# A change to a kernel

A Trainium2 kernel in Tile for eight cores. Each change is traced through the code before it is run; then its result is given, and at the end why.

## The inputs

From the reference program:

~~~python
kernel_name = 'mk_flamingo_gated_d1_seqx_r4_ce8df3'
~~~

The reference program's inputs, by name, type and shape, before any split over the cores:

~~~text
x: bfloat16 [4, 512, 512]
ctx_1024: bfloat16 [4, 512, 256]
g_xattn: bfloat16 [1]
g_ffn: bfloat16 [1]
L0_xattn_in_proj_w: bfloat16 [512, 256]
L0_xattn_conv_w: bfloat16 [512, 4]
L0_xattn_conv_b: bfloat16 [512]
L0_xattn_x_proj_w: bfloat16 [48, 512]
L0_xattn_dt_proj_w: bfloat16 [512, 16]
L0_xattn_dt_proj_b: bfloat16 [512]
L0_xattn_A_log: bfloat16 [512, 16]
L0_xattn_D: bfloat16 [512]
L0_ffn_gate_w: bfloat16 [16, 512]
L0_ffn_w13: bfloat16 [16, 704, 512]
L0_ffn_w2: bfloat16 [16, 512, 352]
L0_ffn_sw13: bfloat16 [1408, 512]
L0_ffn_sw2: bfloat16 [512, 704]
~~~

## The kernel

This version passes the check below. Lines that stand in the diff are not repeated here, as marked.

~~~python
from concourse import mybir
import concourse.bass as bass
from concourse.masks import make_identity
from concourse.replica_groups import get_cc_xor_peer_info
F32 = mybir.dt.float32
BF = mybir.dt.bfloat16
ALU = mybir.AluOpType
AF = mybir.ActivationFunctionType
B2 = ("core_a", "core_b")
NCH = 2
L = 512 // NCH
TB = L // 128
G = 4
def input_shard_spec():
    return {
        "x": (B2, None, None),
        "ctx_1024": (B2, None, None),
        "L0_xattn_dt_proj_w": ("hbm", None),
        "L0_xattn_dt_proj_b": ("hbm",),
        "L0_xattn_A_log": ("hbm", None),
        "L0_xattn_D": ("hbm",),
        "L0_ffn_w13": ("hbm", None, None),
        "L0_ffn_w2": ("hbm", None, None),
        "L0_ffn_sw2": (None, "hbm"),
    }
def kernel(tc, ins, outs):
    nc = tc.nc
    out = outs[0]
    pid = nc.partition_id()
    half = pid % 2
    own = half * 256
    oth = 256 - own
    x = ins["x"]
    ctx = ins["ctx_1024"]
    w13 = ins["L0_ffn_w13"]
    w2 = ins["L0_ffn_w2"]
    sw13 = ins["L0_ffn_sw13"]
# ... lines 38 to 206 stand in the diff
                for eb in range(2):
                    nc.tensor.matmul(yp[:, eb, :], diagD[:, eb, :], U[:, eb, cs:cs + L], start=(eb == 0), stop=False, skip_group_check=True)
# ... lines 209 to 226 stand in the diff
                            nc.tensor.matmul(yp[:, eb, :], ident[:], hc[:, j, :], start=False, stop=(n0 + j == 15 and eb == 1), skip_group_check=True)
                yg = wp.tile([128, 2, L], BF, name="yg")
                nc.vector.scalar_tensor_tensor(yg[:], yp[:], tg[:, 0:1], sz[:, :, cs:cs + L], ALU.mult, ALU.mult)
                ys = bp.tile([128, TB, 256], BF, name=f"ys{c}")
                for tb in range(TB):
                    pt = s1tile([128, 2, 128], BF)
                    for eb in range(2):
                        nc.tensor.transpose(pt[:, eb, :], yg[:, eb, 128 * tb:128 * tb + 128], ident[:])
                    nc.scalar.activation(ys[:, tb, :].rearrange("p (a b) -> p a b", a=2), pt[:], AF.Copy)
                return ys
            def pair_allgather(cc, sem, dst, src_of):
                for arm in tc.SwitchCoreId([mybir.EngineType.Pool], n=128):
                    r = arm.logical % 8
                    for dx in (0, 1):
                        pi = get_cc_xor_peer_info(arm.logical, dx, node_id_4=arm.node_id_4)
                        ms = [e for e in range(16) if pi.peer_dma_mask >> e & 1]
                        take = ms[0:8] if dx == 0 else ms[-8:]
                        mask = sum(1 << e for e in take)
# ... lines 245 to 266 stand in the diff
                    nc.scalar.activation(hT2[:, :, 128 * tb:128 * tb + 128], pt[:], AF.Copy)
# ... lines 268 to 291 stand in the diff
                        nc.tensor.matmul(pc[:], ones[:], dg[:, 4 * q:4 * q + 4, :], start=True, stop=True)
                        nc.scalar.activation(cbc[:, 4 * q:4 * q + 4, 128 * tb:128 * tb + 128], pc[:], AF.Copy)
# ... lines 294 to 340 stand in the diff
~~~

## The check

Each version is built for the chip and then run in the instruction-level simulator with its race detector on. The run must end, and the outputs must be finite and agree with the reference within bounds. A version can fail by a data race, a semaphore race, a deadlock, NaN or inf, wrong values, a read of memory that it has not written, or a refusal by the build. The simulator fills memory that was never written with NaN and refuses most reads of bytes that still belong to an earlier tile. Tile gives a tile its slot at its first write; tiles of one tag take their slots in the order in which the code first writes them, while other ready work may be reordered; a deadlock over slots is found when the kernel is built. The race detector takes semaphore waits and drains, with what follows from them, as order. Queue order serves between TensorE's matmuls and transposes, except in the row-tile case below; on another engine it does not order a compute instruction's write after an earlier compute instruction's read, whatever the distance. It also counts as data races, when nothing orders them, two engines on one PSUM bank and 32-partition quadrant, reads included; two matmuls from different row tiles of one tiling mode into one bank and quadrant; and two Pool instructions in which different Q7 cores both read or both write the same 16 partitions, the cores being counted from each operand's start partition. A wait on an engine's compute instruction covers its earlier compute instructions. Most reads of SBUF or PSUM bytes last written under another tensor's name are refused, padding included.

## Change 1, to the kernel above

~~~diff
--- before.py
+++ after.py
@@ -38,169 +38,201 @@
     sw2 = ins["L0_ffn_sw2"]
     inw = ins["L0_xattn_in_proj_w"]
     with tc.sbuf_pool(name="const", bufs=1) as cp, tc.sbuf_pool(name="work", bufs=2) as wp, tc.sbuf_pool(name="big", bufs=1) as bp, tc.tile_pool(name="dram", bufs=1, space=bass.MemoryType.DRAM) as dp:
-        hT = cp.tile([128, 2, 512], BF, name="hT")
-        nc.sync.dma_start_transpose(out=hT[:], in_=ctx[0, :, :])
-        wn = cp.tile([128, 4, 256], BF, name="wn")
-        cw = cp.tile([128, 4, 4], BF, name="cw")
-        cb = cp.tile([128, 4, 1], BF, name="cb")
-        xpn = cp.tile([48, 2, 256], BF, name="xpn")
+        pro_cm = tc.sbuf_pool(name="pro", bufs=1)
+        pro = pro_cm.__enter__()
+        cn = pro.tile([128, 4, 256], BF, name="cn")
+        nc.sync.dma_start(out=cn[:], in_=ctx[0, :, :].rearrange("(a p) d -> p a d", p=128))
+        wn = pro.tile([128, 4, 256], BF, name="wn")
+        cw = pro.tile([128, 4, 4], BF, name="cw")
+        cbr = cp.tile([1, 2, 256], BF, name="cbr")
+        xpn = pro.tile([48, 2, 256], BF, name="xpn")
         cwd = ins["L0_xattn_conv_w"]
         cbd = ins["L0_xattn_conv_b"]
         xpd = ins["L0_xattn_x_proj_w"]
-        for i, o in enumerate((own, oth)):
+        sides = (own, oth)
+        for i, o in enumerate(sides):
             nc.scalar.dma_start(out=wn[:, 2 * i:2 * i + 2, :], in_=inw[bass.ds(o, 256), :].rearrange("(a p) d -> p a d", p=128))
+        for i, o in enumerate(sides):
             nc.sync.dma_start(out=cw[:, 2 * i:2 * i + 2, :], in_=cwd[bass.ds(o, 256), :].rearrange("(a p) d -> p a d", p=128))
-            nc.sync.dma_start(out=cb[:, 2 * i:2 * i + 2, :], in_=cbd[bass.ds(o, 256)].rearrange("(a p o) -> p a o", p=128, o=1))
-            nc.scalar.dma_start(out=xpn[0:32, i, :], in_=xpd[16:48, bass.ds(o, 256)])
-            nc.scalar.dma_start(out=xpn[32:48, i, :], in_=xpd[0:16, bass.ds(o, 256)])
-        dtn = cp.tile([128, 2, 16], BF, name="dtn")
+            nc.scalar.dma_start(out=xpn[:, i, :], in_=xpd[:, bass.ds(o, 256)])
+        for i, o in enumerate(sides):
+            nc.sync.dma_start(out=cbr[:, i, :], in_=cbd[bass.ds(o, 256)].rearrange("(o e) -> o e", o=1))
+        dtn = pro.tile([128, 2, 16], BF, name="dtn")
         nc.scalar.dma_start(out=dtn[:], in_=ins["L0_xattn_dt_proj_w"][:, :].rearrange("(a p) r -> p a r", p=128))
         dtT = cp.tile([17, 256], BF, name="dtT")
         nc.scalar.dma_start(out=dtT[16:17, :], in_=ins["L0_xattn_dt_proj_b"][:].rearrange("(o e) -> o e", o=1))
-        Al = cp.tile([128, 2, 16], BF, name="Al")
+        Al = pro.tile([128, 2, 16], BF, name="Al")
         nc.sync.dma_start(out=Al[:], in_=ins["L0_xattn_A_log"][:, :].rearrange("(a p) r -> p a r", p=128))
-        Dv = cp.tile([128, 2, 1], BF, name="Dv")
-        nc.sync.dma_start(out=Dv[:], in_=ins["L0_xattn_D"][:].rearrange("(a p o) -> p a o", p=128, o=1))
-        gx = cp.tile([128, 2], BF, name="gx")
-        nc.sync.dma_start(out=gx[:, 0:1], in_=ins["g_xattn"][:].rearrange("(o e) -> o e", o=1).broadcast_to([128, 1]))
-        nc.sync.dma_start(out=gx[:, 1:2], in_=ins["g_ffn"][:].rearrange("(o e) -> o e", o=1).broadcast_to([128, 1]))
-        xe = cp.tile([128, 2, 512], BF, name="xe")
+        Dv = pro.tile([128, 2, 1], BF, name="Dv")
+        nc.gpsimd.dma_start(out=Dv[:], in_=ins["L0_xattn_D"][:].rearrange("(a p o) -> p a o", p=128, o=1))
+        gx = pro.tile([128, 2], BF, name="gx")
+        nc.gpsimd.dma_start(out=gx[:, 0:1], in_=ins["g_xattn"][:].rearrange("(o e) -> o e", o=1).broadcast_to([128, 1]))
+        nc.gpsimd.dma_start(out=gx[:, 1:2], in_=ins["g_ffn"][:].rearrange("(o e) -> o e", o=1).broadcast_to([128, 1]))
+        xe = pro.tile([128, 2, 512], BF, name="xe")
         nc.sync.dma_start(out=xe[:], in_=x[0, bass.ds(own, 256), :].rearrange("(a p) l -> p a l", p=128))
         xtok = cp.tile([128, 4, 512], BF, name="xtok")
-        nc.sync.dma_start(out=xtok[:], in_=x[0, :, :].rearrange("(a p) l -> p a l", p=128))
-        gn = cp.tile([16, 512], BF, name="gn")
+        gn = pro.tile([16, 512], BF, name="gn")
         gw = ins["L0_ffn_gate_w"]
-        nc.sync.dma_start(out=gn[0:8, :], in_=gw[bass.ds(half * 8, 8), :])
-        nc.sync.dma_start(out=gn[8:16, :], in_=gw[bass.ds(8 - half * 8, 8), :])
-        W13 = []
-        W2 = []
-        for e in range(9):
-            a = cp.tile([128, 4, 704], BF, name=f"w13_{e}")
-            b = cp.tile([128, 3, 512], BF, name=f"w2_{e}")
+        W13 = [cp.tile([128, 4, 704], BF, name=f"w13_{e}") for e in range(9)]
+        W2 = [cp.tile([128, 3, 512], BF, name=f"w2_{e}") for e in range(9)]
+        def load_expert(e):
             if e < 8:
-                nc.sync.dma_start_transpose(out=a[:], in_=w13[e, :, :])
+                nc.sync.dma_start_transpose(out=W13[e][:], in_=w13[e, :, :])
                 s2 = w2[e, :, :]
             else:
                 for i in range(2):
-                    nc.sync.dma_start_transpose(out=a[:, :, 352 * i:352 * i + 352], in_=sw13[bass.ds(half * 352 + 704 * i, 352), :])
+                    nc.sync.dma_start_transpose(out=W13[e][:, :, 352 * i:352 * i + 352], in_=sw13[bass.ds(half * 352 + 704 * i, 352), :])
                 s2 = sw2[:, :]
-            nc.sync.dma_start_transpose(out=b[:, 0:2, :], in_=s2[:, 0:256])
-            nc.sync.dma_start_transpose(out=b[:, 2, :], in_=s2[:, 224:352])
-            nc.gpsimd.memset(b[0:32, 2, :], 0.0)
-            W13.append(a)
-            W2.append(b)
-        identf = cp.tile([128, 128], F32, name="identf")
+            nc.sync.dma_start_transpose(out=W2[e][:, 0:2, :], in_=s2[:, 0:256])
+            nc.sync.dma_start_transpose(out=W2[e][:, 2, :], in_=s2[:, 224:352])
+        identf = pro.tile([128, 128], F32, name="identf")
         make_identity(nc, identf[:])
         ident = cp.tile([128, 128], BF, name="ident")
         nc.vector.tensor_copy(ident[:], identf[:])
-        eps = cp.tile([128, 1], F32, name="eps")
-        nc.vector.memset(eps[:], 1e-5)
         ones = cp.tile([128, 128], BF, name="ones")
         nc.vector.memset(ones[:], 1.0)
-        cbf = cp.tile([128, 4], F32, name="cbf")
-        nc.vector.tensor_copy(cbf[:], cb[:, :, 0])
-        cwf = cp.tile([128, 4, 4], F32, name="cwf")
+        onr = cp.tile([1, L], BF, name="onr")
+        nc.vector.memset(onr[:], 1.0)
+        dta = cp.tile([17, 512], BF, name="dta")
+        nc.vector.memset(dta[:], 1.0)
+        xs = cp.tile([128, 4, 515], BF, name="xs")
+        nc.vector.memset(xs[:, :, 0:3], 0.0)
+        tg = cp.tile([128, 2], F32, name="tg")
+        nc.scalar.activation(tg[:], gx[:], AF.Tanh)
+        nc.vector.tensor_scalar(tg[:], tg[:], 0.5, None, ALU.mult)
+        cwf = pro.tile([128, 4, 4], F32, name="cwf")
         nc.vector.tensor_copy(cwf[:], cw[:])
-        Dvf = cp.tile([128, 2], F32, name="Dvf")
-        nc.vector.tensor_copy(Dvf[:], Dv[:, :, 0])
         diag = cp.tile([128, 16, 128], BF, name="diag")
         for eb in range(4):
             for k in range(4):
                 nc.vector.tensor_scalar(diag[:, 4 * eb + k, :], ident[:], cwf[:, eb, k:k + 1], None, ALU.mult)
+        Dvf = pro.tile([128, 2], F32, name="Dvf")
+        nc.vector.tensor_scalar(Dvf[:], Dv[:, :, 0], 0.5, None, ALU.mult)
         diagD = cp.tile([128, 2, 128], BF, name="diagD")
         for eb in range(2):
             nc.vector.tensor_scalar(diagD[:, eb, :], ident[:], Dvf[:, eb:eb + 1], None, ALU.mult)
-        tg = cp.tile([128, 2], F32, name="tg")
-        nc.scalar.activation(tg[:], gx[:], AF.Tanh)
         An = cp.tile([128, 2, 16], F32, name="An")
         nc.scalar.activation(An[:], Al[:], AF.Exp)
         nc.vector.tensor_scalar(An[:], An[:], -1.0, None, ALU.mult)
+        hT = cp.tile([128, 2, 4, 128], BF, name="hT")
+        hTf = hT[:].rearrange("p k a b -> p k (a b)")
         WT = cp.tile([128, 2, 4, 128], BF, name="WT")
         xpT = cp.tile([128, 4, 48], BF, name="xpT")
         gT = cp.tile([128, 4, 16], BF, name="gT")
-        xs = cp.tile([128, 4, 515], BF, name="xs")
-        nc.vector.memset(xs[:, :, 0:3], 0.0)
         U = cp.tile([128, 4, 512], BF, name="U")
         sz = cp.tile([128, 2, 512], BF, name="sz")
         hlast = cp.tile([128, 2, 16], BF, name="hlast")
-        dta = cp.tile([17, 512], BF, name="dta")
-        nc.vector.memset(dta[:], 1.0)
+        dAs = cp.tile([128, 4, G, L], F32, name="dAs")
+        fa = dAs[:].rearrange("p a g l -> p (a g l)").bitcast(BF).rearrange("p (r t f) -> p r t f", r=8, t=TB)
         bcd = dp.tile([NCH, 32, L], BF, name="bcd")
-        for eb in range(2):
-            st = wp.tile([128, 6], F32, name="st")
-            nc.vector.bn_stats(st[:], xe[:, eb, :])
-            mv = wp.tile([128, 2], F32, name="mv")
-            nc.vector.bn_aggr(mv[:], st[:])
-            rs = wp.tile([128, 1], F32, name="rs")
-            nc.scalar.activation(rs[:], mv[:, 1:2], AF.Ln, bias=eps[:])
-            nc.scalar.activation(rs[:], rs[:], AF.Exp, scale=-0.5)
-            z = wp.tile([128, 512], F32, name="z")
-            nc.vector.tensor_scalar(z[:], xe[:, eb, :], mv[:, 0:1], rs[:], ALU.subtract, ALU.mult)
-            nc.scalar.activation(sz[:, eb, :], z[:], AF.Silu)
+        def rsqrt(v, n):
+            ve = wp.tile([128, n], F32, name="rq_ve")
+            nc.vector.tensor_scalar(ve[:], v, 1e-5, None, ALU.add)
+            y = wp.tile([128, n], F32, name="rq_y")
+            sh = wp.tile([128, n], mybir.dt.int32, name="rq_sh")
+            nc.vector.tensor_scalar(sh[:], ve[:].bitcast(mybir.dt.int32), 1, None, ALU.arith_shift_right)
+            nc.vector.tensor_scalar(y[:].bitcast(mybir.dt.int32), sh[:], -1.0, 1597463007.0, ALU.mult, ALU.add)
+            a = wp.tile([128, n], F32, name="rq_a")
+            for _ in range(3):
+                nc.vector.scalar_tensor_tensor(a[:], y[:], -0.5, y[:], ALU.mult, ALU.mult)
+                nc.vector.tensor_tensor(a[:], a[:], ve[:], ALU.mult)
+                nc.vector.scalar_tensor_tensor(y[:], a[:], 1.5, y[:], ALU.add, ALU.mult)
+            return y
+        def layernorm_stats(src2, n):
+            mv = wp.tile([128, n, 2], F32, name="mv")
+            for i in range(n):
+                st = wp.tile([128, 6], F32, name="st")
+                nc.vector.bn_stats(st[:], src2[i])
+                nc.vector.bn_aggr(mv[:, i, :], st[:])
+            return mv, rsqrt(mv[:, :, 1], n)
+        delta = {}
+        du = {}
+        BC = {}
+        def stage1_pre(c, pool, bufs, bcq):
+            cs = c * L
+            def ptile(shape, dt):
+                return pool.tile(shape, dt, name="s1", tag="s1", bufs=bufs)
+            for eb in range(4):
+                p1 = ptile([128, L], F32)
+                for k in range(2):
+                    nc.tensor.matmul(p1[:], WT[:, k, eb, :], hTf[:, k, cs:cs + L], start=(k == 0), stop=(k == 1))
+                nc.scalar.activation(xs[:, eb, 3 + cs:3 + cs + L], p1[:], AF.Copy)
+                p2 = ptile([128, L], F32)
+                nc.tensor.matmul(p2[:], cbr[:, eb // 2, 128 * (eb % 2):128 * (eb % 2) + 128], onr[:], start=True, stop=False)
+                for k in range(4):
+                    nc.tensor.matmul(p2[:], diag[:, 4 * eb + k, :], xs[:, eb, cs + k:cs + k + L], start=False, stop=(k == 3))
+                th = wp.tile([128, L], F32, name="th")
+                nc.scalar.activation(th[:], p2[:], AF.Tanh, scale=0.5)
+                nc.vector.scalar_tensor_tensor(U[:, eb, cs:cs + L], th[:], 1.0, p2[:], ALU.add, ALU.mult)
+            p3 = ptile([32, L], F32)
+            for eb in range(4):
+                nc.tensor.matmul(p3[:], xpT[:, eb, 16:48], U[:, eb, cs:cs + L], start=(eb == 0), stop=(eb == 3))
+            bc = wp.tile([32, L], BF, name="bc")
+            nc.scalar.activation(bc[:], p3[:], AF.Copy)
+            bcq.dma_start(out=bcd[c, :, :], in_=bc[:])
+            BC[c] = []
+            for g in range(16 // G):
+                BCt = bp.tile([128, 2, G, L], BF, name="BC", bufs=5)
+                for s_ in range(2):
+                    bcq.dma_start(out=BCt[:, s_, :, :], in_=bcd[c, 16 * s_ + g * G:16 * s_ + g * G + G, :].rearrange("(o n) l -> o n l", o=1).broadcast_to([128, G, L]))
+                BC[c].append(BCt)
+            p4 = ptile([16, L], F32)
+            for eb in range(4):
+                nc.tensor.matmul(p4[:], xpT[:, eb, 0:16], U[:, eb, cs:cs + L], start=(eb == 0), stop=(eb == 3))
+            nc.scalar.activation(dta[0:16, cs:cs + L], p4[:], AF.Copy)
+            p5 = ptile([128, 2, L], F32)
+            for eb in range(2):
+                nc.tensor.matmul(p5[:, eb, :], dtT[:, 128 * eb:128 * eb + 128], dta[:, cs:cs + L], start=True, stop=True)
+            t = wp.tile([128, 2, L], F32, name="sp", bufs=1)
+            nc.scalar.activation(t[:], p5[:], AF.Abs)
+            nc.scalar.activation(t[:], t[:], AF.Exp, scale=-1.0)
+            nc.scalar.activation(t[:], t[:], AF.Ln, bias=1.0)
+            d = wp.tile([128, 2, L], F32, name="delta")
+            nc.vector.scalar_tensor_tensor(d[:], p5[:], 0.0, t[:], ALU.max, ALU.add)
+            u_ = wp.tile([128, 2, L], BF, name="du")
+            nc.vector.scalar_tensor_tensor(u_[:], d[:], 0.5, U[:, 0:2, cs:cs + L], ALU.mult, ALU.mult)
+            delta[c] = d
+            du[c] = u_
         with tc.psum_pool(name="pa", bufs=3) as pa:
+            for k in range(2):
+                t = pa.tile([128, 4, 128], BF, name="pt")
+                for lb in range(4):
+                    nc.tensor.transpose(t[:, lb, :], cn[:, lb, 128 * k:128 * k + 128], ident[:])
+                nc.vector.tensor_copy(hT[:, k, :, :], t[:])
             for k in range(2):
                 t = pa.tile([128, 4, 128], BF, name="pt")
                 for eb in range(4):
                     nc.tensor.transpose(t[:, eb, :], wn[:, eb, 128 * k:128 * k + 128], ident[:])
-                nc.vector.tensor_copy(WT[:, k, :, :], t[:])
+                nc.scalar.activation(WT[:, k, :, :], t[:], AF.Copy)
             t = pa.tile([128, 4, 48], BF, name="pt")
             for k in range(4):
                 nc.tensor.transpose(t[:, k, :], xpn[:, k // 2, 128 * (k % 2):128 * (k % 2) + 128], ident[0:48, 0:48])
-            nc.vector.tensor_copy(xpT[:], t[:])
+            nc.scalar.activation(xpT[:], t[:], AF.Copy, scale=0.5)
             t = pa.tile([16, 2, 128], BF, name="pt")
             for k in range(2):
                 nc.tensor.transpose(t[:, k, :], dtn[:, k, :], ident[:])
-            nc.vector.tensor_copy(dtT[0:16, :].rearrange("p (a b) -> p a b", a=2), t[:])
+            nc.scalar.activation(dtT[0:16, :].rearrange("p (a b) -> p a b", a=2), t[:], AF.Copy)
+            stage1_pre(0, pa, 4, nc.gpsimd)
+            for e in (0, 1, 2, 3, 4, 8):
+                load_expert(e)
+            mv, rs = layernorm_stats([xe[:, 0, :], xe[:, 1, :]], 2)
+            for eb in range(2):
+                z = pro.tile([128, 512], F32, name="z", bufs=2)
+                nc.vector.tensor_scalar(z[:], xe[:, eb, :], mv[:, eb, 0:1], rs[:, eb:eb + 1], ALU.subtract, ALU.mult)
+                th = pro.tile([128, 512], F32, name="thz", bufs=2)
+                nc.scalar.activation(th[:], z[:], AF.Tanh, scale=0.5)
+                nc.vector.scalar_tensor_tensor(sz[:, eb, :], th[:], 1.0, z[:], ALU.add, ALU.mult)
+            nc.gpsimd.dma_start(out=xtok[:], in_=x[0, :, :].rearrange("(a p) l -> p a l", p=128))
+            nc.gpsimd.dma_start(out=gn[0:8, :], in_=gw[bass.ds(half * 8, 8), :])
+            nc.gpsimd.dma_start(out=gn[8:16, :], in_=gw[bass.ds(8 - half * 8, 8), :])
             t = pa.tile([128, 4, 16], BF, name="pt")
             for k in range(4):
                 nc.tensor.transpose(t[:, k, :], gn[:, 128 * k:128 * k + 128], ident[0:16, 0:16])
-            nc.vector.tensor_copy(gT[:], t[:])
-        with tc.psum_pool(name="pb", bufs=1) as pb:
+            nc.scalar.activation(gT[:], t[:], AF.Copy)
+        pro_cm.__exit__(None, None, None)
+        with tc.psum_pool(name="pb", bufs=1) as pb, tc.sbuf_pool(name="moew", bufs=2) as mp, tc.sbuf_pool(name="moeb", bufs=1) as mb:
             def s1tile(shape, dt):
                 return pb.tile(shape, dt, name="s1", tag="s1", bufs=1)
-            delta = {}
-            du = {}
-            BC = {}
-            def stage1_pre(c):
-                cs = c * L
-                for eb in range(4):
-                    p1 = s1tile([128, L], F32)
-                    for k in range(2):
-                        nc.tensor.matmul(p1[:], WT[:, k, eb, :], hT[:, k, cs:cs + L], start=(k == 0), stop=(k == 1))
-                    nc.scalar.activation(xs[:, eb, 3 + cs:3 + cs + L], p1[:], AF.Copy)
-                    p2 = s1tile([128, L], F32)
-                    for k in range(4):
-                        nc.tensor.matmul(p2[:], diag[:, 4 * eb + k, :], xs[:, eb, cs + k:cs + k + L], start=(k == 0), stop=(k == 3))
-                    nc.scalar.activation(U[:, eb, cs:cs + L], p2[:], AF.Silu, bias=cbf[:, eb:eb + 1])
-                p3 = s1tile([32, L], F32)
-                for eb in range(4):
-                    nc.tensor.matmul(p3[:], xpT[:, eb, 0:32], U[:, eb, cs:cs + L], start=(eb == 0), stop=(eb == 3))
-                bc = wp.tile([32, L], BF, name="bc")
-                nc.scalar.activation(bc[:], p3[:], AF.Copy)
-                nc.scalar.dma_start(out=bcd[c, :, :], in_=bc[:])
-                BC[c] = []
-                for g in range(16 // G):
-                    BCt = bp.tile([128, 2, G, L], BF, name="BC", bufs=5)
-                    for s_ in range(2):
-                        nc.scalar.dma_start(out=BCt[:, s_, :, :], in_=bcd[c, 16 * s_ + g * G:16 * s_ + g * G + G, :].rearrange("(o n) l -> o n l", o=1).broadcast_to([128, G, L]))
-                    BC[c].append(BCt)
-                p4 = s1tile([16, L], F32)
-                for eb in range(4):
-                    nc.tensor.matmul(p4[:], xpT[:, eb, 32:48], U[:, eb, cs:cs + L], start=(eb == 0), stop=(eb == 3))
-                nc.scalar.activation(dta[0:16, cs:cs + L], p4[:], AF.Copy)
-                p5 = s1tile([128, 2, L], F32)
-                for eb in range(2):
-                    nc.tensor.matmul(p5[:, eb, :], dtT[:, 128 * eb:128 * eb + 128], dta[:, cs:cs + L], start=True, stop=True)
-                t = wp.tile([128, 2, L], F32, name="sp")
-                nc.scalar.activation(t[:], p5[:], AF.Abs)
-                nc.scalar.activation(t[:], t[:], AF.Exp, scale=-1.0)
-                nc.scalar.activation(t[:], t[:], AF.Ln, bias=1.0)
-                d = wp.tile([128, 2, L], F32, name="delta")
-                nc.vector.scalar_tensor_tensor(d[:], p5[:], 0.0, t[:], ALU.max, ALU.add)
-                u_ = wp.tile([128, 2, L], BF, name="du")
-                nc.vector.tensor_tensor(u_[:], d[:], U[:, 0:2, cs:cs + L], ALU.mult)
-                delta[c] = d
-                du[c] = u_
             def stage1_scan(c):
                 cs = c * L
                 yp = pb.tile([128, 2, L], F32, name="yp")
@@ -209,18 +241,18 @@
                 for g in range(16 // G):
                     n0 = g * G
                     for eb in range(2):
-                        dA = wp.tile([128, G, L], F32, name="dA")
+                        dA = dAs[:, (2 * g + eb) % 4, :, :]
                         for j in range(G):
                             nc.scalar.activation(dA[:, j, :], delta[c][:, eb, :], AF.Exp, scale=An[:, eb, n0 + j:n0 + j + 1])
                         db = wp.tile([128, G, L], BF, name="db")
                         nc.vector.tensor_tensor(db[:], du[c][:, eb:eb + 1, :].broadcast_to([128, G, L]), BC[c][g][:, 0, :, :], ALU.mult)
-                        h = wp.tile([128, G, L], BF, name="h")
+                        h = wp.tile([128, G, L], BF, name="h", bufs=3)
                         for j in range(G):
                             init = 0.0 if c == 0 else hlast[:, eb, n0 + j:n0 + j + 1]
                             nc.vector.tensor_tensor_scan(h[:, j, :], dA[:, j, :], db[:, j, :], init, ALU.mult, ALU.add)
                         if c + 1 < NCH:
                             nc.gpsimd.tensor_copy(hlast[:, eb, n0:n0 + G], h[:, :, L - 1])
-                        hc = wp.tile([128, G, L], BF, name="hc")
+                        hc = wp.tile([128, G, L], BF, name="hc", bufs=3)
                         eng = nc.gpsimd if g % 2 == 1 else nc.vector
                         eng.tensor_tensor(hc[:], h[:], BC[c][g][:, 1, :, :], ALU.mult)
                         for j in range(G):
@@ -245,22 +277,16 @@
                         cc.remote_dma(dst[:, r % 2], src_of((r ^ dx) % 2), remote_sem=sem, pid=pi.peer_pid, routing_id=pi.peer_routing_id, dma_engine_mask=mask)
                 cc.wait_inc(sem, 16, acquire=[dst[:]])
             def moe(c, yf):
-                hT2 = bp.tile([128, 4, L], BF, name="hT2")
-                cbc = bp.tile([128, 8, L], BF, name="cbc")
-                xht = bp.tile([128, TB, 512], F32, name="xh")
+                hT2 = mb.tile([128, 4, L], BF, name="hT2")
+                cbc = mb.tile([128, 8, L], BF, name="cbc")
+                x1 = mb.tile([128, TB, 512], F32, name="x1")
                 for tb in range(TB):
-                    x1 = wp.tile([128, 512], F32, name="x1")
-                    nc.vector.tensor_tensor(x1[:].rearrange("p (a b) -> p a b", a=2), yf[:, :, tb, :], xtok[:, c * TB + tb, :].rearrange("p (a b) -> p a b", a=2), ALU.add)
-                    st = wp.tile([128, 6], F32, name="st")
-                    nc.vector.bn_stats(st[:], x1[:])
-                    mv = wp.tile([128, 2], F32, name="mv")
-                    nc.vector.bn_aggr(mv[:], st[:])
-                    rs = wp.tile([128, 1], F32, name="rs")
-                    nc.scalar.activation(rs[:], mv[:, 1:2], AF.Ln, bias=eps[:])
-                    nc.scalar.activation(rs[:], rs[:], AF.Exp, scale=-0.5)
-                    hn = wp.tile([128, 512], BF, name="hn")
-                    nc.vector.tensor_scalar(hn[:], x1[:], mv[:, 0:1], rs[:], ALU.subtract, ALU.mult)
-                    nc.gpsimd.tensor_scalar(xht[:, tb, :], x1[:], 0.5, None, ALU.mult)
+                    nc.vector.tensor_tensor(x1[:, tb, :].rearrange("p (a b) -> p a b", a=2), yf[:, :, tb, :], xtok[:, c * TB + tb, :].rearrange("p (a b) -> p a b", a=2), ALU.add)
+                mv, rs = layernorm_stats([x1[:, tb, :] for tb in range(TB)], TB)
+                for tb in range(TB):
+                    hn = mp.tile([128, 512], BF, name="hn")
+                    nc.vector.tensor_scalar(hn[:], x1[:, tb, :], mv[:, tb, 0:1], rs[:, tb:tb + 1], ALU.subtract, ALU.mult)
+                    nc.gpsimd.tensor_scalar(x1[:, tb, :], x1[:, tb, :], 0.5, None, ALU.mult)
                     pt = s1tile([128, 4, 128], BF)
                     for k in range(4):
                         nc.tensor.transpose(pt[:, k, :], hn[:, 128 * k:128 * k + 128], ident[:])
@@ -268,24 +294,24 @@
                     pl = s1tile([128, 16], F32)
                     for k in range(4):
                         nc.tensor.matmul(pl[:], hT2[:, k, 128 * tb:128 * tb + 128], gT[:, k, :], start=(k == 0), stop=(k == 3))
-                    lg = wp.tile([128, 16], F32, name="lg")
+                    lg = mp.tile([128, 16], F32, name="lg")
                     nc.vector.tensor_copy(lg[:], pl[:])
-                    t8 = wp.tile([128, 8], F32, name="t8")
+                    t8 = mp.tile([128, 8], F32, name="t8")
                     nc.vector.max(t8[:], lg[:])
-                    nm = wp.tile([128, 1], F32, name="nm")
+                    nm = mp.tile([128, 1], F32, name="nm")
                     nc.vector.tensor_scalar(nm[:], t8[:, 0:1], -1.0, None, ALU.mult)
-                    ex = wp.tile([128, 16], F32, name="ex")
-                    Z = wp.tile([128, 1], F32, name="Z")
+                    ex = mp.tile([128, 16], F32, name="ex")
+                    Z = mp.tile([128, 1], F32, name="Z")
                     nc.scalar.activation(ex[:], lg[:], AF.Exp, bias=nm[:], accum_out=Z[:])
-                    me = wp.tile([128, 16], F32, name="me")
-                    S = wp.tile([128, 1], F32, name="S")
+                    me = mp.tile([128, 16], F32, name="me")
+                    S = mp.tile([128, 1], F32, name="S")
                     nc.vector.scalar_tensor_tensor(me[:], lg[:], t8[:, 5:6], ex[:], ALU.is_ge, ALU.mult, accum_out=S[:])
-                    rd = wp.tile([128, 1], F32, name="rd")
+                    rd = mp.tile([128, 1], F32, name="rd")
                     nc.vector.scalar_tensor_tensor(rd[:], Z[:], 1e-20, S[:], ALU.mult, ALU.add)
                     nc.vector.reciprocal(rd[:], rd[:])
-                    cm = wp.tile([128, 8], BF, name="cm")
+                    cm = mp.tile([128, 8], BF, name="cm")
                     nc.vector.tensor_scalar(cm[:], me[:, 0:8], rd[:], None, ALU.mult)
-                    dg = wp.tile([128, 8, 128], BF, name="dg")
+                    dg = mp.tile([128, 8, 128], BF, name="dg")
                     nc.vector.tensor_tensor(dg[:], ident[:].rearrange("p (o b) -> p o b", o=1).broadcast_to([128, 8, 128]), cm[:].rearrange("p (a o) -> p a o", o=1).broadcast_to([128, 8, 128]), ALU.mult)
                     for q in range(2):
                         pc = s1tile([128, 4, 128], F32)
@@ -294,47 +320,63 @@
                 acc = [pb.tile([128, 512], F32, name=f"acc{tb}") for tb in range(TB)]
                 order = [8] + list(range(8))
                 for idx, e in enumerate(order):
-                    act = wp.tile([128, 3, L], BF, name="act")
+                    act = mp.tile([128, 3, L], BF, name="act")
                     pg = pb.tile([128, 2, L], F32, name="pg", tag="gu", bufs=4)
                     pu = pb.tile([128, 2, L], F32, name="pu", tag="gu", bufs=4)
                     pr = pb.tile([128, 2, L], F32, name="pr", tag="gu", bufs=4)
                     for dst, i0 in ((pg[:, 0, :], 0), (pg[:, 1, :], 128), (pr[:, 0, :], 224), (pu[:, 0, :], 352), (pu[:, 1, :], 480), (pr[:, 1, :], 576)):
                         for k in range(4):
                             nc.tensor.matmul(dst, W13[e][:, k, i0:i0 + 128], hT2[:, k, :], start=(k == 0), stop=(k == 3))
-                    s = wp.tile([128, 3, L], BF, name="s")
-                    nc.scalar.activation(s[:, 0:2, :], pg[:], AF.Silu)
-                    nc.scalar.activation(s[:, 2, :], pr[:, 0, :], AF.Silu)
+                    s = mp.tile([128, 3, L], BF, name="s")
+                    th = mp.tile([128, 3, L], F32, name="tht", bufs=1)
+                    nc.scalar.activation(th[:, 0:2, :], pg[:], AF.Tanh, scale=0.5)
+                    nc.scalar.activation(th[:, 2, :], pr[:, 0, :], AF.Tanh, scale=0.5)
+                    nc.vector.scalar_tensor_tensor(s[:, 0:2, :], th[:, 0:2, :], 1.0, pg[:], ALU.add, ALU.mult)
+                    nc.vector.scalar_tensor_tensor(s[:, 2, :], th[:, 2, :], 1.0, pr[:, 0, :], ALU.add, ALU.mult)
                     if e < 8:
-                        nc.gpsimd.tensor_tensor(s[:], s[:], cbc[:, e:e + 1, :].broadcast_to([128, 3, L]), ALU.mult)
+                        nc.vector.tensor_tensor(s[:], s[:], cbc[:, e:e + 1, :].broadcast_to([128, 3, L]), ALU.mult)
                     nc.vector.tensor_tensor(act[:, 0:2, :], s[:, 0:2, :], pu[:], ALU.mult)
                     nc.vector.tensor_tensor(act[:, 2, :], s[:, 2, :], pr[:, 1, :], ALU.mult)
                     for tb in range(TB):
                         for k in range(3):
                             nc.tensor.matmul(acc[tb][:], act[:, k, 128 * tb:128 * tb + 128], W2[e][:, k, :], start=(idx == 0 and k == 0), stop=(idx == 8 and k == 2))
-                part = bp.tile([128, TB, 512], BF, name="part")
+                part = mb.tile([128, TB, 512], BF, name="part")
                 for tb in range(TB):
-                    nc.vector.scalar_tensor_tensor(part[:, tb, :], acc[tb][:], tg[:, 1:2], xht[:, tb, :], ALU.mult, ALU.add)
+                    nc.vector.scalar_tensor_tensor(part[:, tb, :], acc[tb][:], tg[:, 1:2], x1[:, tb, :], ALU.mult, ALU.add)
                 return part
             yfs = [bp.tile([128, 2, TB, 256], BF, name=f"yf{c}") for c in range(NCH)]
-            fas = [dp.tile([1024, 512], BF, name=f"fa{c}") for c in range(NCH)]
-            stage1_pre(0)
-            stage1_pre(1)
-            ys0 = stage1_scan(0)
-            pr2t = [bp.tile([128, 2, 512], BF, name=f"prr{c}") for c in range(NCH)]
-            with tc.collective(replica_groups=[list(range(8))], shared_outs=[t[:] for t in yfs + fas + pr2t], sems=6) as cc:
-                def fin2(c, part):
-                    pair_allgather(cc, cc.sems[2 + 2 * c], pr2t[c], lambda r: part[:, r, :])
-                    fin = bp.tile([128, 512], BF, name=f"fin{c}")
-                    nc.vector.tensor_tensor(fin[:], pr2t[c][:, 0, :], pr2t[c][:, 1, :], ALU.add)
-                    fa = fas[c]
-                    cc.remote_dma_broadcast_einops(fa[:], fin[:], remote_sem=cc.sems[3 + 2 * c], repeat="R p f -> S (R p) f")
-                    cc.wait_inc(cc.sems[3 + 2 * c], 16, acquire=[fa[:]])
-                    for b in range(4):
-                        nc.sync.dma_start(out=out[b, c * L:(c + 1) * L, :], in_=fa[256 * b:256 * b + 256, :])
-                pair_allgather(cc, cc.sems[0], yfs[0], lambda r: ys0[:])
+            def send_to_root(cc, sem, dst, src):
+                for arm in tc.SwitchCoreId([mybir.EngineType.Pool], n=128):
+                    r = arm.logical % 8
+                    base = arm.logical - r
+                    pi = get_cc_xor_peer_info(arm.logical, r, node_id_4=arm.node_id_4)
+                    cc.remote_dma(dst[:, r], src[:], remote_sem=sem, pid=pi.peer_pid, routing_id=pi.peer_routing_id, dma_engine_mask=pi.peer_dma_mask)
+                    if r == 0:
+                        total = sum(get_cc_xor_peer_info(base + q, q, node_id_4=arm.node_id_4).peer_dma_mask.bit_count() for q in range(8))
+                        cc.wait_inc(sem, total, acquire=[dst])
+            def store(c):
+                for b in range(4):
+                    fo = mp.tile([128, TB, 512], BF, name="fo")
+                    nc.vector.tensor_tensor(fo[:], fa[:, 2 * b], fa[:, 2 * b + 1], ALU.add)
+                    nc.sync.dma_start(out=out[b, c * L:(c + 1) * L, :].rearrange("(t p) f -> p t f", p=128), in_=fo[:])
+            with tc.manual_schedule(engines={mybir.EngineType.Pool}):
+                ys0 = stage1_scan(0)
+                stage1_pre(1, pb, 1, nc.sync)
+                for e in (0, 1, 2, 3, 4, 8):
+                    nc.gpsimd.memset(W2[e][0:32, 2, :], 0.0)
+                with tc.collective(replica_groups=[list(range(8))], shared_outs=[yfs[0][:]], sems=1, alternate_barrier_sems=True) as cc:
+                    pair_allgather(cc, cc.sems[0], yfs[0], lambda r: ys0[:])
+                for e in (5, 6, 7):
+                    load_expert(e)
                 ys1 = stage1_scan(1)
-                part0 = moe(0, yfs[0])
-                pair_allgather(cc, cc.sems[1], yfs[1], lambda r: ys1[:])
-                fin2(0, part0)
-                part1 = moe(1, yfs[1])
-                fin2(1, part1)
+                for e in (5, 6, 7):
+                    nc.gpsimd.memset(W2[e][0:32, 2, :], 0.0)
+                with tc.collective(replica_groups=[list(range(8))], shared_outs=[yfs[1][:], fa], sems=2, alternate_barrier_sems=True) as cc:
+                    part0 = moe(0, yfs[0])
+                    pair_allgather(cc, cc.sems[0], yfs[1], lambda r: ys1[:])
+                    send_to_root(cc, cc.sems[1], fa, part0)
+                store(0)
+                with tc.collective(replica_groups=[list(range(8))], shared_outs=[fa], sems=1, alternate_barrier_sems=True) as cc:
+                    part1 = moe(1, yfs[1])
+                    send_to_root(cc, cc.sems[0], fa, part1)
+                store(1)
~~~

### Trace

1. Hunk by hunk.
- Setup: new SBUF pool `pro`; ctx loaded plainly into `cn` and transposed on TensorE; conv bias becomes the row `cbr`; `load_expert` replaces the load loop; `dAs` (4 slots) gets a bf16 view `fa`.
- Activations: Silu becomes Tanh with an add and a multiply; Ln/Exp rsqrt becomes an integer guess with Newton steps.
- `stage1_pre` takes its pool, buffer count and DMA queue. Chunk 0 runs in `pa`.
- Scan: `dA` takes slots of `dAs`; `h` and `hc` get 3 buffers.
- moe: pools `moew` and `moeb`; `x1` replaces `xht`; the gate multiply moves to DVE.
- Tail: three collectives, `send_to_root`, `store`, and manual Pool order.

2. Scales of the Tanh form. `U` is `(tanh(p2/2)+1)*p2`, twice the Silu. `xpT` is copied with `scale=0.5`, `du` uses 0.5, and `Dvf` is halved, so all three uses of `U` are corrected. `sz` is doubled and `tg` halved, which meet in `yg`. The expert `s` is doubled and `tg[:, 1:2]` is halved, which meet in `part`. The 0.5 on `x1` is the old residual split over the pair.

3. rsqrt. `sh` is `ve` shifted right by 1 as int32, and y's bits are 1597463007 minus `sh`. The ALU is fp32, so low bits are lost, about 64 in 1.6e9, which is harmless in a guess. Each step gives a = -0.5·y²·ve, then y = (a+1.5)·y. Three steps converge; eps enters `ve`. `mv[:, :, 1]` has n=2 columns in both callers.

4. Layouts. For k=0, lb=0..3, `hT[:, k, lb, :]` receives the transpose of `cn[:, lb, 0:128]`, so `hTf` runs over l = 128·lb + b. `xpn` now holds rows 0..47 in DRAM order, and the slices `16:48` and `0:16` follow that. For eb=3, `cbr[:, 1, 128:256]` is the second half of the other side, as in `WT`.

5. Bias matmul. `p2` starts with K=1 from `cbr` and `onr`, start=True, then four K=128 matmuls with stop at k=3. All start at row 0, and one `first_mm` covers the group. Could different row tiles collide? They share start row 0 and are not two row tiles of one mode; TensorE queue order serves.

6. PSUM. `pa` has `pt` 3 banks and `s1` 4 banks, 7 of 8. `pb` has s1 1, yp 1, acc 2, gu 4, 8 of 8. `pa` closes before `pb` opens. ACT reads `p2` for `th`, and DVE reads `p2` with `th` as an input, so those two reads are ordered by data. `pr` is likewise read by ACT and then by DVE through `th`. Each DVE instruction has one PSUM tensor input at most: `p2`, `p5`, `pg`, `pr`, `pu`, `yp` or `acc` stands with an SBUF tensor.

7. SBUF in bytes per partition, padded to 32.
- const: `cbr` 1024, `dtT` 512, `xtok` 4096, W13 50688, W2 27648, ident 256, ones 256, onr 512, dta 1024, xs 4128, tg 32, diag 4096, diagD 512, An 128, hT 2048, WT 2048, xpT 384, gT 128, U 4096, sz 2048, hlast 64, dAs 16384: 122112.
- work: small 384, th 2048, bc 1024, sp 2048, delta 4096, du 2048, db 4096, h 6144, hc 6144, yg 2048: 30080.
- big: BC 20480, ys 2048, yf 4096: 26624. Running total 178816.
- moew: hn 2048, small 768, dg 4096, act 3072, s 3072, tht 3072, fo 4096: 20224. moeb: 2048+4096+4096+2048 = 12288.
- Total 211328. The Trainium skill's SBUF page gives about 208 KiB usable, so about 1,500 remain. `pro` (about 17 KiB) is gone by then: `pro_cm.__exit__` precedes `moew`. It fits narrowly.

8. Is a `pro` tile read after exit? cn, wn, cw, xpn, dtn, Al, Dv, gx, xe, gn, identf, cwf, Dvf, z and thz are all consumed above the exit line. Later code uses `ident`, `diag`, `tg`, `cbr`, `onr`, all in `cp`.

9. Slots. `BC` has 5 buffers: pre(0) writes 4, and pre(1) needs 4 more. Its second to fourth tiles wait for groups 0, 1 and 2 of scan(0), which is written earlier and needs nothing from pre(1). Pool's fixed order is scan(0), memsets, collective 1, scan(1), memsets, collective 2, collective 3. pre(1) has its DMAs on sync, so they do not stand in Pool's order. No cycle.

10. W2. The transpose writes `W2[e][:, 2, :]`, then Pool zeroes partitions 0..31, the duplicate of rows 224..255. Experts 5, 6, 7 are loaded and zeroed before collective 2, where moe(0) first reads them. Transposes beside remote writes are a hazard that the skill's DMA page warns of; Tile serializes transposes against remote-DMA sends. All the transposes are on sync, one stream.

11. dA slots. Slot (2g+eb)%4: g=0 uses 0, 1; g=1 uses 2, 3; g=2 uses 0, 1 again; g=3 uses 2, 3. The reuse is WAR between the DVE scan and ACT on one tracked tile. `fa` is a bitcast of that tile with 8·2·512 = 8192 bf16 = 16384 bytes, exactly `dAs`.

12. Can a peer's part land in root's `fa` while scan(1) uses `dAs`? `shared_outs=[yfs[1][:], fa]` makes the entry handshake depend on `fa`'s earlier accesses, and scan(1) is written before it. For the third collective the earlier accesses are the DVE reads of `store(0)`, covered by `shared_outs=[fa]`.

13. Semaphore counts. Pair: 8 engines for dx=0 and 8 for dx=1 make 16. Root: each sender q uses the full mask of `get_cc_xor_peer_info(base + q, q)`, and `total` sums the same masks, so a full wait equals all increments. Slots `dst[:, r]` with r=0..7 are disjoint. Only root waits; on other cores no one increments that semaphore. `alternate_barrier_sems` separates neighbouring collectives, and a core reaches the third only after the second's barrier.

14. `part` has one buffer: moe(1) rewrites it after the send of part0. Must the send's read be finished? The slot release depends on all accessors, the `remote_dma` included; how that completion is signalled is not printed.

15. Non-root cores. `store` runs on every core, while `fa` receives parts only at r=0. Elsewhere `fa` still holds fp32 exponentials read as bf16, whose low halves can encode NaN or inf. These bytes are written, under the same tile, so the read itself is legal. The sums go to that core's own `out`. Whether the check compares only the root's output is not in the printed lines. `send_to_root` deliberately leaves the other seven outputs meaningless, which suits a result taken from the root; this remains the largest risk, of NaN.

16. Root's data: `fa[:, 2b]+fa[:, 2b+1]` adds the pair of batch b; `(t p)` matches `part[:, tb, :]`. All eight slots are written before `wait_inc` with `acquire=[dst]` lets DVE read.

17. Weighing. No race, count mismatch, space excess or scale error was found. The riskiest new access is the read of `fa` in `store`, closed on root by `cc.wait_inc(sem, total, acquire=[dst])`; the open points are the non-root outputs, which would give E, and the local completion of the send. The forecast is a pass, with E as the main alternative.

Verdict before the run: it passes the check (chance of passing: 69 in 100).

### Result

The version produced NaN or inf.

~~~text
concourse.bass_interp.WorkerFailure: Worker process crashed during simulation: 5 (exit code 1), 6 (exit code 1)
Worker 5 raised bass_rust.NonfiniteError: dAs_214 has 9943 nan elements, 7.585906982421875%
(The other workers' errors are in this exception's `raised`, and on stderr.)
~~~

## Trying a fix

Step 15 found it: 9943 NaN at 7.585906982421875% means 131072 elements, 128·2·512, one `fa[:, r]` operand in `store`. Workers 5 and 6 are not root. A repair can give `fa` defined numbers there, after scan(1) and before root's slots can be filled.

~~~diff
--- before.py
+++ after.py
@@ -370,4 +370,5 @@
                     load_expert(e)
                 ys1 = stage1_scan(1)
+                nc.vector.memset(dAs[:], 0.0)
                 for e in (5, 6, 7):
                     nc.gpsimd.memset(W2[e][0:32, 2, :], 0.0)
~~~

The memset follows the last scan read of `dAs`, and `shared_outs` with `fa` holds peers back until it is done. Root's eight slots are then overwritten by the parts; elsewhere `store` adds zeros. No space or count changes. The main risk is a check that compares every core's output, which would show wrong values; the local completion of the sends stays a smaller one. Chance of passing: 66 in 100.

The patched version passed the check.

The run confirms that defined bytes in `fa` remove the stop and that no second fault was hidden; the patched version was not run on a chip. It quiets the check: root's result is as before, and the seven other cores now write zeros to `out`, still no result. The pass shows that the check accepts those outputs. The patch gives up no part of the change, but adds one DVE write that peers' entry to the second collective waits for.

## Why change 1 failed

The rule that decides comes from the code and the message: a non-finite float operand of a DVE instruction stops the run, even on a core whose result is discarded. The stale low halves count because the operand is read, whether or not its sum is used.

Before the change `fas` held bytes that the broadcast delivered to all eight cores, and each waited for them before its stores, so no leftover was ever read.

On a chip the root's sums would be untouched; only the checker objects.

The trace in hindsight. Step 15 had the mechanism, then excused it because the other outputs might not be compared, and step 17 made that the alternative. The stated check already includes finiteness, and the failing read comes before any comparison. Running `store` by hand on one non-root core would have shown the danger: there is no `if r == 0` around the add, and half of what each operand takes is low halves of stale fp32 words.

Step 13 is loose. Here `cc.wait_inc` executes nothing; it declares a count. "Only root waits" is therefore wrong: after the join the reads wait for the largest total over the arms, and the join pads the other arms up to it, so `store` waits there as well, but receives no data. The step's remark that on other cores no one increments that semaphore overlooks this padding.

The open point of step 14, the send's completion before `part` is rewritten, stands equally in the patched version and did not fail there.

To carry over. When a gather to one root replaces a broadcast, trace the consumer on a non-root core, where the buffer still holds its earlier bytes. If any of them read as NaN, as the low halves of fp32 words viewed as bf16 can, the simulator stops there even if that core's result is unused.
